# A change to a kernel

A Trainium2 kernel in Tile for eight cores. Each change is traced through the code before it is run; then its result is given, and at the end why.

## The inputs

From the reference program:

~~~python
kernel_name = 'mk_adj_resnorm_d2_adj_r2_8fed75'
_drawn_inputs = setup_float32
def setup_float32(seed: int=0):
    np.random.seed(seed)
    _w = jnp.asarray
    def _rec_inputs():
        import jax
        import jax.numpy as jnp
        _gk = jax.random.key(0)
        x = -0.0005207 + 1.001 * jax.random.normal(jax.random.fold_in(_gk, 1), (8192, 128), jnp.float32)
        _a = jax.random.bernoulli(jax.random.fold_in(_gk, 2), 0.000976562, (8192, 8192))
        _a = jnp.logical_or(_a, jnp.eye(8192, dtype=bool))
        _af = _a.astype(jnp.float32)
        _af = _af * jax.random.uniform(jax.random.fold_in(_gk, 3), (8192, 8192), jnp.float32, 0.05, 1)
        adj = _af
        return (x, adj)
    x, adj = _rec_inputs()
    def _L0_gnn_setup():
        import jax, jax.numpy as jnp
        import numpy as np
        IN_DIM = 128
        OUT_DIM = 128
        N = 8192
        key = jax.random.key(0)
        k_x, k_adj, k_w, k_b = jax.random.split(key, 4)
        x = jax.random.normal(k_x, (N, IN_DIM), dtype=jnp.float32)
        adj = jax.random.uniform(k_adj, (N, N), dtype=jnp.float32)
        bound = 1.0 / np.sqrt(2 * IN_DIM)
        W = jax.random.uniform(k_w, (OUT_DIM, 2 * IN_DIM), dtype=jnp.float32, minval=-bound, maxval=bound)
        b = jax.random.uniform(k_b, (OUT_DIM,), dtype=jnp.float32, minval=-bound, maxval=bound)
        return {'x': x, 'adj': adj, 'W': W, 'b': b}
    _L0_gnn_all = _L0_gnn_setup()
    _L0_gnn_in = {k: v for k, v in _L0_gnn_all.items() if k in ('W', 'b')}
    del _L0_gnn_all
    def _L1_gnn_setup():
        import jax, jax.numpy as jnp
        import numpy as np
        ALPHA = 0.1
        N, F = (8192, 128)
        key = jax.random.key(0)
        k1, k2, k3 = jax.random.split(key, 3)
        x = jax.random.normal(k1, (N, F), dtype=jnp.float32)
        adj = jax.random.uniform(k2, (N, N), dtype=jnp.float32)
        h = jax.random.normal(k3, (N, F), dtype=jnp.float32)
        return {'x': x, 'adj': adj, 'h': h}
    _L1_gnn_all = _L1_gnn_setup()
    _L1_gnn_in = {k: v for k, v in _L1_gnn_all.items() if k in ('h',)}
    del _L1_gnn_all
    return {'x': x, 'adj': adj, 'L0_gnn_W': _L0_gnn_in['W'], 'L0_gnn_b': _L0_gnn_in['b'], 'L1_gnn_h': _L1_gnn_in['h']}
def setup_float32(seed=0):
    import zlib
    import numpy as np
    out = dict(_drawn_inputs(seed))
    spreads = {}
    factors = {}
    for name, (base, spread) in spreads.items():
        noise = np.random.default_rng([zlib.crc32(name.encode()), seed]).standard_normal(out[name].shape)
        drawn = base * np.exp(spread * noise) if base else spread * noise
        out[name] = jnp.asarray(drawn.astype(out[name].dtype))
    for name, factor in factors.items():
        out[name] = (out[name] * factor).astype(out[name].dtype)
    return out
def setup_inputs():
    return {k: jnp.asarray(v).astype(jnp.bfloat16) for k, v in setup_float32(0).items()}
~~~

## The kernel

This version passes the check below.

~~~python
from collections import deque
from contextlib import ExitStack
from concourse import bass, mybir
from concourse.masks import make_identity
FP = mybir.dt.float32
BF = mybir.dt.bfloat16
ALU = mybir.AluOpType
ACT = mybir.ActivationFunctionType
ENG = mybir.EngineType
GROUPS = [list(range(8))]
EPS = 1e-5
NQ = 8
FG = ((0, 1), (2, 3), (4, 5), (6,), (7,))
BANK = ((0, 0), (0, 1), (1, 0), (1, 1), (2, 0), (2, 1), (1, 2), (3, 0))
FGOF = {q: g for g, qs in enumerate(FG) for q in qs}
HN = 4
PREFETCH = 3
MM = 0.066
X1_WAIT, X1_LAST = 6.5, 5.0
def pace():
    t, ts = 4.0, []
    for n in range(4 * NQ):
        ts.append(t)
        t += 3.2 if n < 3 else 1.6
        if n > 8 and n % 4 == 0:
            t += 0.75
    return ts
def input_shard_spec():
    return {
        "adj": (("core_a", "core_b"), None),
        "L1_gnn_h": (("core_a", "core_b"), None),
    }
def kernel(tc, ins, outs):
    nc = tc.nc
    x, adj, W, b, h = (ins[k] for k in ("x", "adj", "L0_gnn_W", "L0_gnn_b", "L1_gnn_h"))
    out = outs[0]
    pid = nc.sync.partition_id()
    blk = pid // 2
    half = pid % 2
    apid = nc.scalar.partition_id()
    with (
        tc.sbuf_pool(name="const", bufs=1) as cpool,
        tc.sbuf_pool(name="wk", bufs=2) as wk,
        tc.psum_pool(name="pacc", bufs=1) as pacc,
        tc.manual_schedule(engines={ENG.PE, ENG.DVE, ENG.Activation, ENG.SP, ENG.Pool}),
    ):
        idb = cpool.tile([128, 128], BF, name="idb")
        make_identity(nc, idb[:])
        ones = cpool.tile([1, 128], BF, name="ones")
        nc.gpsimd.memset(ones[:], 1.0)
        epst = cpool.tile([128, 1], FP, name="epst")
        nc.gpsimd.memset(epst[:], EPS)
        warm = cpool.tile([128, 1], FP, name="warm")
        nc.scalar.activation(warm[:], epst[:], ACT.Sqrt, bias=epst[:])
        wsb = cpool.tile([128, 256], BF, name="wsb")
        bsb = cpool.tile([1, 128], BF, name="bsb")
        xown = cpool.tile([128, 8, 128], BF, name="xown")
        hsb = cpool.tile([128, 8, 128], BF, name="hsb")
        wT = cpool.tile([128, 2, 128], BF, name="wT")
        xT = cpool.tile([128, 8, 128], BF, name="xT")
        adjT = [cpool.tile([128, 32, 128], FP, name=f"adjT{q}") for q in range(NQ)]
        x1all = [cpool.tile([128, 8, 128], BF, name=f"x1all{q}") for q in range(NQ)]
        x1t = cpool.tile([128, 8, 128], FP, name="x1t")
        adjv = adj[:, :].rearrange("(p b k) (a g m) -> b k a g p m", p=128, b=2, a=4, g=4)
        xv = x[:, :].rearrange("(a p k) d -> a p k d", a=4, k=16)
        hv = h[:, :].rearrange("(p b k) d -> b p k d", b=2, k=8)
        def ln_stats(y, n):
            st = wk.tile([128, n, 6], FP, name=f"st{n}")
            mv = wk.tile([128, n, 2], FP, name=f"mv{n}")
            rs = wk.tile([128, n, 1], FP, name=f"rs{n}")
            for k in range(n):
                nc.vector.bn_stats(st[:, k, :], y[:, k, :])
            for k in range(n):
                nc.vector.bn_aggr(mv[:, k, :], st[:, k, :])
            nc.scalar.activation(rs[:], mv[:, :, 1:2], ACT.Sqrt, bias=epst[:])
            return mv, rs
        def ln_norm(y, mv, rs, dst, n):
            nc.vector.reciprocal(rs[:], rs[:])
            for k in range(n):
                nc.vector.tensor_scalar(dst[:, k, :], y[:, k, :], mv[:, k, 0:1], rs[:, k, 0:1],
                                        ALU.subtract, ALU.mult)
        acc = [pacc.tile([128, 4, 128], FP, name=f"acc{i}") for i in range(4)]
        def blockT(q, a, kk):
            return adjT[q][:, a * 8 + kk // 2, :].bitcast(BF).rearrange("p (i e) -> p e i", e=2)[:, kk % 2, :]
        scr = acc[3][:, 3, :]
        todo = sorted(((rc, kc, a) for rc in range(NQ) for kc in range(NQ) for a in range(4)),
                      key=lambda u: (FGOF[u[0]], u[1], u[0], u[2]))
        started, laid, avail = set(), set(), {}
        clk = {"pe": 0.0}
        def l1_mm(rc, kc, a):
            bank, i = BANK[rc]
            for r in (2 * a, 2 * a + 1):
                nc.tensor.matmul(acc[bank][:, i, :], lhsT=blockT(rc, a, 8 * (r % 2) + kc),
                                 rhs=x1all[kc][:, r, :], start=bank not in started,
                                 stop=(kc == NQ - 1 and r == 7), skip_group_check=True)
                started.add(bank)
            clk["pe"] += 2 * MM
        def l1_until(t, most=1000):
            while clk["pe"] < t and most:
                most -= 1
                u = next((u for u in todo if (u[0], u[2]) in laid and clk["pe"] >= avail.get(u[1], 1e9)), None)
                if u is None:
                    nxt = min((v for v in avail.values() if v > clk["pe"]), default=t)
                    clk["pe"] = min(t, nxt)
                else:
                    todo.remove(u)
                    l1_mm(*u)
        st8 = {}
        def send(cc, i, dst, mine):
            inc = cc.remote_dma_broadcast_einops(dst, mine, remote_sem=cc.sems[i], repeat="R p f -> S p R f")
            cc.wait_inc(cc.sems[i], inc, acquire=[dst])
        def epi_a(q):
            y = wk.tile([128, 1, 128], FP, name="y1")
            nc.vector.scalar_tensor_tensor(y[:, 0, :], st8["wp"][:], 0.0, xown[:, q, :], ALU.max, ALU.add)
            st8["ln"] = (y, *ln_stats(y, 1))
        def epi_b(q):
            x1 = wk.tile([128, 1, 128], BF, name="x1")
            ln_norm(*st8["ln"], x1, 1)
            send(st8["cc"], q, x1all[q][:], x1[:, 0, :])
            if q < HN:
                nc.gpsimd.tensor_copy(x1t[:, q, :], x1[:, 0, :])
            else:
                nc.gpsimd.tensor_add(x1t[:, q, :], x1t[:, q, :], x1[:, 0, :])
        with (
            tc.sbuf_pool(name="xp", bufs=1) as xpool,
            tc.sbuf_pool(name="nat", bufs=4) as npool,
            tc.collective(replica_groups=GROUPS, shared_outs=[t[:] for t in x1all], sems=NQ) as cc,
        ):
            st8["cc"] = cc
            nats = deque()
            def load_x(a):
                nc.sync.dma_start(out=xall[:, a].rearrange("p k d -> p (k d)"),
                                  in_=xv[a].rearrange("p k d -> p (k d)"))
            def load(n):
                if n >= 4 * NQ:
                    return
                q, a = n // 4, n % 4
                if 0 < n < 4:
                    load_x(n)
                nt = npool.tile([128, 4, 512], BF, name="nat")
                nc.sync.dma_start(
                    out=nt[:],
                    in_=adjv[bass.ds(half, 1), q, a].rearrange("b g (c v) m -> (b g) c v m", v=4))
                nats.append(nt)
                if n == 0:
                    load_x(0)
                if n == 2:
                    nc.sync.dma_start(out=wsb[:], in_=W[:, :])
                    nc.sync.dma_start(out=bsb[:], in_=b[:].unsqueeze(0))
                if n == 16:
                    nc.sync.dma_start(out=hsb[:].rearrange("p k d -> p (k d)"),
                                      in_=hv[bass.ds(half, 1)].rearrange("b p k d -> p (b k d)"))
            xall = xpool.tile([128, 4, 16, 128], BF, name="xall")
            for n in range(PREFETCH):
                load(n)
            ts = pace()
            def dummy(k):
                for _ in range(k):
                    nc.tensor.matmul(scr, lhsT=idb[:], rhs=idb[:], start=True, stop=True)
            later = {}
            for n in range(4 * NQ):
                q, a = n // 4, n % 4
                if a == 0:
                    hps = pacc.tile([128, 128], FP, name="hps", tag="hps", bufs=2)
                load(n + PREFETCH)
                nt = nats.popleft()
                nc.vector.transpose(
                    adjT[q][:, a * 8:a * 8 + 8, :].rearrange("p s (t v) -> p v s t", v=4),
                    nt[:].bitcast(FP).rearrange("p v (t s) -> p v s t", s=8))
                l1_until(ts[n])
                if n == 3:
                    nc.scalar.copy(xown[:].rearrange("p k d -> p (k d)"),
                                   xall[:].rearrange("p a k d -> p (a k d)")[:, bass.ds(apid * 1024, 1024)])
                    for gg in range(2):
                        px = pacc.tile([128, 4, 128], BF, name="px", tag="misc", bufs=2)
                        for k in range(4):
                            nc.tensor.transpose(px[:, k, :], xown[:, gg * 4 + k, :], idb[:])
                        nc.scalar.copy(xT[:, gg * 4:(gg + 1) * 4, :], px[:])
                if n == 2:
                    pw = pacc.tile([128, 4, 128], BF, name="pw", tag="misc", bufs=2)
                    for k in range(2):
                        nc.tensor.transpose(pw[:, k, :], wsb[:, k * 128:(k + 1) * 128], idb[:])
                    nc.scalar.copy(wT[:], pw[:, 0:2, :])
                if n < 6:
                    dummy(8 if n else 24)
                for kk in range(16):
                    nc.tensor.matmul(hps[:], lhsT=xall[:, a, kk, :], rhs=blockT(q, a, kk),
                                     start=(a == 0 and kk == 0), stop=(a == 3 and kk == 15))
                clk["pe"] = max(clk["pe"], ts[n]) + 16 * MM
                laid.add((q, a))
                if n == 18:
                    h01 = xpool.tile([128, 8, 128], FP, name="h01")
                    nc.gpsimd.tensor_scalar(h01[:], hsb[:], 0.1, None, ALU.mult)
                    nc.gpsimd.tensor_add(x1t[:, 0:HN, :], x1t[:, 0:HN, :], h01[:, 0:HN, :])
                    nc.gpsimd.tensor_copy(x1t[:, HN:, :], h01[:, HN:, :])
                for act in later.pop(n, ()):
                    act()
                if a == 3:
                    hT = wk.tile([128, 128], BF, name="hT")
                    nc.scalar.copy(hT[:], hps[:])
                    wp = pacc.tile([128, 128], FP, name="wp", tag="misc", bufs=2)
                    nc.tensor.matmul(wp[:], lhsT=xT[:, q, :], rhs=wT[:, 0, :], start=True, stop=False)
                    nc.tensor.matmul(wp[:], lhsT=ones[:], rhs=bsb[:], start=False, stop=False)
                    l1_until(clk["pe"] + 0.3)
                    nc.tensor.matmul(wp[:], lhsT=hT[:], rhs=wT[:, 1, :], start=False, stop=True)
                    clk["pe"] += 0.4
                    st8["wp"] = wp
                    avail[q] = clk["pe"] + (X1_WAIT if q < NQ - 1 else X1_LAST)
                    later[n + 1] = [lambda q=q: epi_a(q)]
                    later[n + 2] = [lambda q=q: epi_b(q)]
            for n in sorted(later):
                for act in later[n]:
                    act()
            l1_until(avail[NQ - 1])
        with ExitStack() as ostack, tc.sbuf_pool(name="og", bufs=1) as opool:
            ov = out[:, :].rearrange("(a p b k) d -> b p a (k d)", a=4, b=2, k=8)
            ogs = [opool.tile([128, 8, len(qs), 128], BF, name=f"og{g}") for g, qs in enumerate(FG)]
            cc = ostack.enter_context(tc.collective(replica_groups=GROUPS, shared_outs=[t[:] for t in ogs], sems=len(FG)))
            for g, qs in enumerate(FG):
                n, k0 = len(qs), qs[0]
                for u in [u for u in todo if u[0] in qs]:
                    l1_mm(*u)
                y = wk.tile([128, n, 128], FP, name=f"y{n}")
                nc.vector.scalar_tensor_tensor(y[:], acc[BANK[k0][0]][:, BANK[k0][1]:BANK[k0][1] + n, :], 0.9, x1t[:, k0:k0 + n, :],
                                               ALU.mult, ALU.add)
                mv, rs = ln_stats(y, n)
                o = wk.tile([128, n, 128], BF, name=f"o{n}")
                ln_norm(y, mv, rs, o, n)
                og = ogs[g]
                send(cc, g, og[:].rearrange("p r k d -> p r (k d)"), o[:].rearrange("p k d -> p (k d)"))
                for bb in range(2):
                    nc.sync.dma_start(out=ov[bb, :, :, k0 * 128:(k0 + n) * 128],
                                      in_=og[:].rearrange("p (a b) k d -> b p a (k d)", b=2)[bb])
~~~

## The check

Each version is built for the chip and then run in the instruction-level simulator with its race detector on. The run must end, and the outputs must be finite and agree with the reference within bounds. A version can fail by a data race, a semaphore race, a deadlock, NaN or inf, wrong values, a read of memory that it has not written, or a refusal by the build. The simulator fills memory that was never written with NaN and refuses most reads of bytes that still belong to an earlier tile. Tile gives a tile its slot at its first write; tiles of one tag take their slots in the order in which the code first writes them, while other ready work may be reordered; a deadlock over slots is found when the kernel is built.

## Change 1, to the kernel above

~~~diff
--- before.py
+++ after.py
@@ -16,7 +16,7 @@
 HN = 4
 PREFETCH = 3
 MM = 0.066
-X1_WAIT, X1_LAST = 6.5, 5.0
+X1_WAIT, X1_LAST = 5.8, 3.8
 def pace():
     t, ts = 4.0, []
     for n in range(4 * NQ):
@@ -67,22 +67,22 @@
         def ln_stats(y, n):
             st = wk.tile([128, n, 6], FP, name=f"st{n}")
             mv = wk.tile([128, n, 2], FP, name=f"mv{n}")
-            rs = wk.tile([128, n, 1], FP, name=f"rs{n}")
+            sd = wk.tile([128, n, 1], FP, name=f"sd{n}")
             for k in range(n):
                 nc.vector.bn_stats(st[:, k, :], y[:, k, :])
             for k in range(n):
                 nc.vector.bn_aggr(mv[:, k, :], st[:, k, :])
-            nc.scalar.activation(rs[:], mv[:, :, 1:2], ACT.Sqrt, bias=epst[:])
-            return mv, rs
-        def ln_norm(y, mv, rs, dst, n):
-            nc.vector.reciprocal(rs[:], rs[:])
+            nc.scalar.activation(sd[:], mv[:, :, 1:2], ACT.Sqrt, bias=epst[:])
+            return mv, sd
+        def ln_norm(eng, y, mv, sd, dst, n):
             for k in range(n):
-                nc.vector.tensor_scalar(dst[:, k, :], y[:, k, :], mv[:, k, 0:1], rs[:, k, 0:1],
-                                        ALU.subtract, ALU.mult)
+                eng.tensor_scalar(dst[:, k, :], y[:, k, :], mv[:, k, 0:1], sd[:, k, 0:1],
+                                  ALU.subtract, ALU.divide)
         acc = [pacc.tile([128, 4, 128], FP, name=f"acc{i}") for i in range(4)]
         def blockT(q, a, kk):
             return adjT[q][:, a * 8 + kk // 2, :].bitcast(BF).rearrange("p (i e) -> p e i", e=2)[:, kk % 2, :]
         scr = acc[3][:, 3, :]
+        wps = [pacc.tile([128, 4, 128], FP, name=f"wp{i}") for i in range(2)]
         todo = sorted(((rc, kc, a) for rc in range(NQ) for kc in range(NQ) for a in range(4)),
                       key=lambda u: (FGOF[u[0]], u[1], u[0], u[2]))
         started, laid, avail = set(), set(), {}
@@ -111,11 +111,11 @@
             cc.wait_inc(cc.sems[i], inc, acquire=[dst])
         def epi_a(q):
             y = wk.tile([128, 1, 128], FP, name="y1")
-            nc.vector.scalar_tensor_tensor(y[:, 0, :], st8["wp"][:], 0.0, xown[:, q, :], ALU.max, ALU.add)
+            nc.vector.scalar_tensor_tensor(y[:, 0, :], wps[q // 4][:, q % 4, :], 0.0, xown[:, q, :], ALU.max, ALU.add)
             st8["ln"] = (y, *ln_stats(y, 1))
         def epi_b(q):
             x1 = wk.tile([128, 1, 128], BF, name="x1")
-            ln_norm(*st8["ln"], x1, 1)
+            ln_norm(nc.gpsimd, *st8["ln"], x1, 1)
             send(st8["cc"], q, x1all[q][:], x1[:, 0, :])
             if q < HN:
                 nc.gpsimd.tensor_copy(x1t[:, q, :], x1[:, 0, :])
@@ -135,15 +135,13 @@
                 if n >= 4 * NQ:
                     return
                 q, a = n // 4, n % 4
-                if 0 < n < 4:
+                if n < 4:
                     load_x(n)
                 nt = npool.tile([128, 4, 512], BF, name="nat")
                 nc.sync.dma_start(
                     out=nt[:],
                     in_=adjv[bass.ds(half, 1), q, a].rearrange("b g (c v) m -> (b g) c v m", v=4))
                 nats.append(nt)
-                if n == 0:
-                    load_x(0)
                 if n == 2:
                     nc.sync.dma_start(out=wsb[:], in_=W[:, :])
                     nc.sync.dma_start(out=bsb[:], in_=b[:].unsqueeze(0))
@@ -172,17 +170,17 @@
                     nc.scalar.copy(xown[:].rearrange("p k d -> p (k d)"),
                                    xall[:].rearrange("p a k d -> p (a k d)")[:, bass.ds(apid * 1024, 1024)])
                     for gg in range(2):
-                        px = pacc.tile([128, 4, 128], BF, name="px", tag="misc", bufs=2)
+                        px = acc[gg][:].rearrange("p k d -> p (k d)").bitcast(BF).rearrange("p (k d) -> p k d", k=8)
                         for k in range(4):
                             nc.tensor.transpose(px[:, k, :], xown[:, gg * 4 + k, :], idb[:])
-                        nc.scalar.copy(xT[:, gg * 4:(gg + 1) * 4, :], px[:])
+                        nc.scalar.copy(xT[:, gg * 4:(gg + 1) * 4, :], px[:, 0:4, :])
                 if n == 2:
-                    pw = pacc.tile([128, 4, 128], BF, name="pw", tag="misc", bufs=2)
+                    pw = acc[2][:].rearrange("p k d -> p (k d)").bitcast(BF).rearrange("p (k d) -> p k d", k=8)
                     for k in range(2):
                         nc.tensor.transpose(pw[:, k, :], wsb[:, k * 128:(k + 1) * 128], idb[:])
                     nc.scalar.copy(wT[:], pw[:, 0:2, :])
-                if n < 6:
-                    dummy(8 if n else 24)
+                if n < 5:
+                    dummy(14 if n else 60)
                 for kk in range(16):
                     nc.tensor.matmul(hps[:], lhsT=xall[:, a, kk, :], rhs=blockT(q, a, kk),
                                      start=(a == 0 and kk == 0), stop=(a == 3 and kk == 15))
@@ -195,16 +193,22 @@
                     nc.gpsimd.tensor_copy(x1t[:, HN:, :], h01[:, HN:, :])
                 for act in later.pop(n, ()):
                     act()
+                if n in (3, 4):
+                    i = n - 3
+                    for k in range(4):
+                        o = wps[i][:, k, :]
+                        nc.tensor.matmul(o, lhsT=ones[:], rhs=bsb[:], start=k == 0, stop=False, skip_group_check=True)
+                    for k in range(4):
+                        o = wps[i][:, k, :]
+                        nc.tensor.matmul(o, lhsT=xT[:, 4 * i + k, :], rhs=wT[:, 0, :], start=False, stop=False,
+                                         skip_group_check=True)
                 if a == 3:
                     hT = wk.tile([128, 128], BF, name="hT")
                     nc.scalar.copy(hT[:], hps[:])
-                    wp = pacc.tile([128, 128], FP, name="wp", tag="misc", bufs=2)
-                    nc.tensor.matmul(wp[:], lhsT=xT[:, q, :], rhs=wT[:, 0, :], start=True, stop=False)
-                    nc.tensor.matmul(wp[:], lhsT=ones[:], rhs=bsb[:], start=False, stop=False)
                     l1_until(clk["pe"] + 0.3)
-                    nc.tensor.matmul(wp[:], lhsT=hT[:], rhs=wT[:, 1, :], start=False, stop=True)
-                    clk["pe"] += 0.4
-                    st8["wp"] = wp
+                    nc.tensor.matmul(wps[q // 4][:, q % 4, :], lhsT=hT[:], rhs=wT[:, 1, :],
+                                     start=False, stop=True, skip_group_check=True)
+                    clk["pe"] += 0.1
                     avail[q] = clk["pe"] + (X1_WAIT if q < NQ - 1 else X1_LAST)
                     later[n + 1] = [lambda q=q: epi_a(q)]
                     later[n + 2] = [lambda q=q: epi_b(q)]
@@ -225,7 +229,7 @@
                                                ALU.mult, ALU.add)
                 mv, rs = ln_stats(y, n)
                 o = wk.tile([128, n, 128], BF, name=f"o{n}")
-                ln_norm(y, mv, rs, o, n)
+                ln_norm(nc.vector, y, mv, rs, o, n)
                 og = ogs[g]
                 send(cc, g, og[:].rearrange("p r k d -> p r (k d)"), o[:].rearrange("p k d -> p (k d)"))
                 for bb in range(2):
~~~

### Trace

1. The hunks in order.
   - `X1_WAIT, X1_LAST` go to 5.8 and 3.8. They feed `avail`, hence where `l1_mm` is placed on PE.
   - `ln_stats` renames `rs` to `sd`. `ln_norm` takes an engine, drops the reciprocal and divides.
   - `wps`: two `[128, 4, 128]` FP PSUM tiles.
   - `epi_a` reads `wps[q // 4][:, q % 4, :]`; `epi_b` normalises on gpsimd.
   - `load_x(0)` moves ahead of the first `nat` DMA.
   - `px` and `pw` become BF views of `acc[0]`, `acc[1]` and `acc[2]`; tag "misc" disappears.
   - Dummies: 60 at n=0, 14 at n=1..4.
   - Bias and x matmuls for four q at once at n=3 and n=4; at `a == 3` only the hT matmul remains.
   - The tail calls `ln_norm(nc.vector, ...)`.

2. PSUM space. Each `acc` tile is 4*128*4 = 2048 B, one bank, so four banks. `hps` is padded to a bank with bufs=2: two. `wps` is 2048 B twice: two. With "misc" gone from all three uses (`px`, `pw`, `wp`), the sum is 4+2+2 = 8 of 8 banks. It fits exactly.

3. Could an L1 matmul now be written ahead of the send that fills its `x1all`? For q=0, n=3: `ts` is 4.0, 7.2, 10.4, 13.6, 15.2, 16.8. After the hps matmuls the clock is 13.6+1.056 = 14.656, then 14.956 after `l1_until(clk["pe"] + 0.3)`, then 15.056. `avail[0]` = 20.856. The send is written at n=5, whose `l1_until(ts[5])` stops at 16.8. The first placement with clock >= 20.856 lies in n=8 or later.
   - Middle, q=3, n=15: the send is written at n=17. `ts[17]` is `ts[15]`+3.2, or +3.95 with the extra from n=16. The clock can overrun a target by one unit of 0.132. `avail[3]` is at least `ts[15]`+1.456+5.8 = `ts[15]`+7.256, well past that.
   - Clock drift: each trip adds 1.056 against a 1.6 step, plus 0.4 once in four trips and an overrun below 0.132, so the clock falls back to `ts`.
   - Last, q=7, n=31: `later[32]` and `later[33]` run in the loop before `l1_until(avail[NQ - 1])`. That call stops once the clock reaches `avail[7]`, so the kc=7 units stay for the tail. They come after the send too.
   Every `l1_mm(kc)` therefore follows `cc.wait_inc(... acquire=[dst])` of its kc in the code, and no early read arises.

4. Can the shorter wait make a cycle across cores? PE stalls on kc data from other cores, each of which needs its own hT matmul of q=kc. That matmul precedes `l1_mm(kc)` in each core's PE order, since `avail[kc]` is set after it. The chain only runs backwards.

5. `acc` as scratch. `pw` at n=2: 512 FP elements bitcast to 1024 BF, k=8, d=128, a legal shape. Transposes write slots 0 and 1, and the copy reads `pw[:, 0:2, :]`. `px` at n=3 writes slots 0..3 and reads `px[:, 0:4, :]`, so nothing unwritten is read. Input and output are both BF, as a transpose needs; the runs are even, so the Trainium skill's PSUM page puts each element at its own address.

6. Does a transpose's leftover data or bit reach an L1 sum? No L1 matmul occurs before clock 20.856, long after n=3. The first one in each bank has `start=bank not in started`, true once, and clears the whole 2 KiB bank's bits over all four quadrants. The bank's other slices then overwrite on first touch. Bank 0: rc 0 starts, rc 1 overwrites. Bank 1: rc 2 first, then rc 3 and rc 6 at index 2. The ACT copies precede those writes in the code, and tracked accesses to the same tile order them.

7. `scr` is `acc[3][:, 3, :]` with start=True. The dummies end at n=4, while bank 3 belongs to rc 7, laid from n=28. No partial sum can be cleared.

8. `wps` accumulation. At n=3, i=0: bias k=0 has start=True, clearing the bank and writing slice 0. k=1..3 find clear bits and overwrite. Four x matmuls then add. These precede the `a == 3` block of the same trip, so the hT matmul for q=0 adds to a complete base. For i=1 at n=4, q=4 arrives at n=19. No later start=True touches either bank, so no slice is lost. `wT` is ready from n=2, `xT` from n=3 above, and `bsb` was loaded in `load(2)`; each has its writer before its reader.

9. Is a DVE read of slice 0 at n=4 in conflict with PE in the same bank? In program order at n=4, `epi_a(0)` comes before the i=1 matmuls, which use the other bank. The next PE writes to `wps[0]` are for q=1 at n=7. Both accesses are to one tile, and same-bank pairs of different engines are serialised by the dependency tracker. The read slice had its last matmul with stop=True; the other slices are merely partial and are not read.

10. The `hT` matmul writes `wps[q // 4]`, and `epi_a` reads the same index through q bound in the lambda. `st8["wp"]` has no remaining reader. The epilogue keys n+1, n+2 are 4,5, 8,9 up to 32,33: no collision.

11. Division. `sd` is sqrt(var + 1e-5), positive. (y - mean)/sd equals the former product with the reciprocal up to rounding. On gpsimd every operand is SBUF: `y1` FP, `mv` and `sd` FP `[128, 1]` slices, `x1` BF; the PSUM read stays on DVE in `epi_a`. Whether the Pool or vector `tensor_scalar` takes `ALU.divide` the Trainium skill does not say directly; its vector page names a divide ALU operation. No printed line forbids it.

12. Pool order. `x1` is written and then read by the send and by `tensor_copy` or `tensor_add` over the same partitions; tracked accesses to the same tile order the Pool read behind the write. The send's DMA is ordered behind the write by tracking. `x1` and `y1` rotate over two slots, with readers a whole q (four trips) apart. The write to `x1t` at q=3 (n=17) still precedes the `h01` add at n=18.

13. Loads. `xall` is created before `load(0)`, and `n < 4` covers slices 0..3 once each; slice 3 is loaded at n=0 through `load(3)`, before the n=3 copy of `xown`.

14. Weighing: no certain fault emerges. The riskiest new access is the reuse of `acc[0..2]` for BF transposes, closed by `start=bank not in started`, which clears the whole bank. The small remaining doubt is the divide on gpsimd being refused or handled differently. The forecast is a pass.

Verdict before the run: it passes the check (chance of passing: 84 in 100).

### Result

The version was refused by the build.

~~~text
AssertionError: tensor_scalar on nc.gpsimd: op0=subtract and op1=divide must each be one of bypass, add, subtract, mult, max, min, is_equal, is_gt, is_ge, is_le, is_lt, the Pool engine's TENSOR_SCALAR op set (neuron-cc: NCC_IXCG966 "Instruction engine check failed (Pool)"; a bit-vector op pair is a Vector-engine-only form there, NCC_IBIR766). not_equal and the bit-vector ops run on nc.vector.tensor_scalar; divide, pow, mod and abs_max on neither engine's tensor_scalar
~~~

## Trying a fix

The message refuses `op1=divide` in a `tensor_scalar` on `nc.gpsimd`: the Pool list has subtract and mult, but no divide, and it adds that divide runs on neither engine's `tensor_scalar`. `epi_b` passes `nc.gpsimd` to `ln_norm`, whose changed line holds `ALU.subtract, ALU.divide`. That line sets off the refusal, and the tail's `ln_norm(nc.vector, ...)` would be refused by the same rule. Step 11 had left the operation's legality open. A repair has to supply 1/`sd` before the scaling and use mult. One `nc.vector.reciprocal` inside `ln_norm` serves both callers, leaves the normalisation of `epi_b` on Pool, and uses the call that the passing version had. Only moving `epi_b` back to the Vector engine would not cure it.

~~~diff
--- before.py
+++ after.py
@@ -76,7 +76,8 @@
             return mv, sd
         def ln_norm(eng, y, mv, sd, dst, n):
+            nc.vector.reciprocal(sd[:], sd[:])
             for k in range(n):
                 eng.tensor_scalar(dst[:, k, :], y[:, k, :], mv[:, k, 0:1], sd[:, k, 0:1],
-                                  ALU.subtract, ALU.divide)
+                                  ALU.subtract, ALU.mult)
         acc = [pacc.tile([128, 4, 128], FP, name=f"acc{i}") for i in range(4)]
         def blockT(q, a, kk):
~~~

Subtract and mult are both in the Pool list, and all operands of that call lie in SBUF. The reciprocal overwrites `sd` before its readers, and tracking orders the Pool read after it. No tile is added, so PSUM stays at 8 of 8 banks. What remains is a second fault that the build refusal hid: the BF views of `acc`, the shared accumulation in `wps`, or the earlier L1 placements. The trace's steps 3, 6 and 8 speak against these. Chance of passing: 87 in 100.

The patched version passed the check.

The run confirms that `ALU.subtract, ALU.mult` with `nc.vector.reciprocal` is accepted, and the check passes; the patched version was not run on a chip. The patch cures the fault and keeps `epi_b`'s normalisation on Pool. It gives up the removal of the reciprocal, so Pool waits for one more Vector instruction on `sd`. The reciprocal could equally stand at the end of `ln_stats`, in `epi_a`'s half of the work.

## Why change 1 failed

The rule that decides comes from the message alone: each of op0 and op1 of a `tensor_scalar` must be in the operator set of the engine that issues it. Before the change `nc.vector.reciprocal(rs[:], rs[:])` took the reciprocal in an instruction of its own, so the `tensor_scalar` needed only a subtraction and a multiplication.

On a chip. The build refuses this version, so no program exists and nothing reaches a chip.

The trace in hindsight. Step 11 went wrong. It reached the exact instruction, settled engines, dtypes and memory, and then accepted the operator because "No printed line forbids it". Absence of a rule was taken as permission. The divide operation that it cites from the Trainium skill's VectorE page is an ALU operation inside `Reciprocal`, which says nothing about `tensor_scalar` on either engine. The printed diff showed the warning: an existing reciprocal and multiply were replaced by `ALU.divide`, an operator that no other line of the kernel uses, on an engine new to this call. The same step put the question for the vector `tensor_scalar` as well, and let the tail's `nc.vector` call pass on the same ground. Step 14 named the refusal as a small doubt and ranked the BF transposes into `acc[0..2]` above it; the patched version keeps those transposes and passes.

Two figures in step 3 are also off. `ts[7]` is 20.0, so after the hps matmuls of n=7 the clock is 21.056, past 20.856, and `l1_until(clk["pe"] + 0.3)` can place kc=0 units already at n=7, not n=8. And `ts[17]` is `ts[15]`+3.95 without alternative. The send at n=5 still comes first, so its conclusion stands.

To carry over. When a change gives a `tensor_scalar` a new ALU operator or moves it to `nc.gpsimd`, check each of op0 and op1 against that engine's permitted set; here divide is allowed on neither engine's `tensor_scalar`.
